# Adapter weight loading, its completion semaphores and the split of the first x tile, moved to chunk granularity

A Trainium2 kernel in raw Bass, reviewed for correctness before it was run.

## The reference

~~~python
import numpy as np
import jax
import jax.numpy as jnp
def _softmax(x, axis=-1):
    return jax.nn.softmax(x, axis=axis)
def _gelu(x):
    return jax.nn.gelu(x, approximate=True)
def _silu(x):
    return jax.nn.silu(x)
def _sigmoid(x):
    return jax.nn.sigmoid(x)
def _layernorm(x, axis=-1, eps=1e-05):
    m = jnp.mean(x, axis=axis, keepdims=True)
    v = jnp.var(x, axis=axis, keepdims=True)
    return (x - m) / jnp.sqrt(v + eps)
def _scatter_add(tgt, idx, src, axis=0):
    return tgt.at[idx].add(src)
def _segment_sum(src, seg, n):
    return jax.ops.segment_sum(src, seg, n)
kernel_name = 'mk_cond_resid_d1_seqx_r8_a8d91d'
def setup_inputs(seed: int=0):
    np.random.seed(seed)
    _w = jnp.asarray
    def _rec_inputs():
        import jax
        import jax.numpy as jnp
        _rk = jax.random.key(seed)
        x = -0.000125 + 0.9999 * jax.random.normal(jax.random.fold_in(_rk, 1), (128, 32, 512), jnp.float32)
        _lenS = 32 - jax.random.randint(jax.random.fold_in(_rk, 7), (128,), 0, max(1, 32 // 4) + 1, jnp.int32)
        _lenS2 = 32 - jax.random.randint(jax.random.fold_in(_rk, 8), (128,), 0, max(1, 32 // 4) + 1, jnp.int32)
        itok_B_3_7 = jax.random.randint(jax.random.fold_in(_rk, 11), (128,), 3, 8, jnp.int32)
        return (x, itok_B_3_7)
    x, itok_B_3_7 = _rec_inputs()
    def _L0_cond_setup():
        import jax, jax.numpy as jnp
        import numpy as np
        MAX_LORAS, OUT, IN = (8, 512, 512)
        B, S = (4, 256)
        key = jax.random.key(seed)
        k1, k2, k3 = jax.random.split(key, 3)
        x = jax.random.normal(k1, (B, S, IN), dtype=jnp.float32)
        weight = jax.random.normal(k2, (MAX_LORAS, OUT, IN), dtype=jnp.float32) * 0.02
        adapter_ids = jax.random.randint(k3, (B,), 0, MAX_LORAS, dtype=jnp.int32)
        return {'x': x, 'weight': weight, 'adapter_ids': adapter_ids}
    _L0_cond_all = _L0_cond_setup()
    _L0_cond_in = {k: v for k, v in _L0_cond_all.items() if k in ('weight',)}
    del _L0_cond_all
    return {'x': x, 'itok_B_3_7': itok_B_3_7, 'L0_cond_weight': _L0_cond_in['weight']}
def reference(x, itok_B_3_7, L0_cond_weight):
    import jax
    import jax.numpy as jnp
    def _L0_cond_ref(x, weight, adapter_ids):
        import jax, jax.numpy as jnp
        import numpy as np
        MAX_LORAS, OUT, IN = (8, 512, 512)
        B, S = (4, 256)
        w = weight[adapter_ids]
        return jnp.einsum('bsi,boi->bso', x, w)
    x = x + _L0_cond_ref(x, L0_cond_weight, itok_B_3_7)
    return x
_drawn_inputs = setup_inputs
def setup_inputs(seed=0):
    import zlib
    import numpy as np
    out = dict(_drawn_inputs(seed))
    spreads = {}
    factors = {}
    for name, (base, spread) in spreads.items():
        noise = np.random.default_rng([zlib.crc32(name.encode()), seed]).standard_normal(out[name].shape)
        drawn = base * np.exp(spread * noise) if base else spread * noise
        out[name] = jnp.asarray(drawn.astype(out[name].dtype))
    for name, factor in factors.items():
        out[name] = (out[name] * factor).astype(out[name].dtype)
    return out
~~~

## The kernel before

This version passed the check below.

~~~python
from contextlib import ExitStack
import numpy as np
import concourse.bass as bass
from concourse import mybir
from concourse.alu_op_type import AluOpType as ALU
B, S, D, ADAPTERS = 128, 32, 512, 8
P = 128
SEQS = P // S
MIN_TILES = B // SEQS
FIRST_TILES = 2
MAX_TILES = FIRST_TILES + (B + (ADAPTERS - 1) * (SEQS - 1)) // SEQS
SLOTS = SEQS * MAX_TILES
CHUNKS = D // P
X_BUFS = 10
XT_BUFS = 4
W_BUFS = 2
NEEDED_FROM = (0, 2, 7, 11, 15, 20, 24, 28)
OUT_BANKS = 4
OUT_BUFS = 8
LEAD = XT_BUFS
TAIL_FROM = 31
PAIR = 2
NEXT_SLOTS = 6 * SEQS
FIRST_ADAPTER = ADAPTERS - 1
FIRST_KEY = 2048
POOL_TILE = 3
WARM = 2 * P
WARM_UPS = (8, 1, 7, 3, 6)
FIRST_ORDER = (("hi", "hi", 0), ("hi", "lo", 0), ("hi", "hi", 1), ("hi", "lo", 1), ("hi", "hi", 2), ("lo", "hi", 0),
               ("lo", "hi", 1), ("lo", "hi", 2), ("hi", "lo", 2), ("hi", "hi", 3), ("lo", "hi", 3), ("hi", "lo", 3))
NO_ROW = B * S
TAIL_SLOTS = SLOTS - SEQS * TAIL_FROM
KEY = ADAPTERS
MAX_KEY = B * KEY + ADAPTERS - 1 + FIRST_KEY
IN_TABLE = "the table is written from slots that the program has counted itself, all below this bound"
def routed_adapter_kernel(nc, x_t, ids, w_t, out):
    f32, f32r, bf16, i32 = (mybir.dt.float32, mybir.dt.float32r, mybir.dt.bfloat16, mybir.dt.int32)
    COPY = mybir.ActivationFunctionType.Copy
    SP_ENGINE, ACT_ENGINE, POOL_ENGINE = mybir.EngineType.SP, mybir.EngineType.Activation, mybir.EngineType.Pool
    out_rows = out.rearrange("b s d -> (b s) d")
    ctx = ExitStack()
    with ctx:
        def sb(name, shape, dt):
            return ctx.enter_context(nc.sbuf_tensor(name, shape, dt))
        def ps(name, shape, dt):
            return ctx.enter_context(nc.psum_tensor(name, shape, dt))
        def sem(name):
            return ctx.enter_context(nc.semaphore(name))
        w_hi = sb("w_hi", [P, ADAPTERS, CHUNKS, D], f32r)
        w_lo = sb("w_lo", [P, ADAPTERS, CHUNKS, D], f32r)
        w_raw = [sb(f"w_raw{n}", [P, CHUNKS, D], f32) for n in range(W_BUFS)]
        x_raw = [sb(f"x_raw{n}", [P, SEQS, CHUNKS, S], f32) for n in range(X_BUFS)]
        xt_hi = [sb(f"xt_hi{n}", [P, CHUNKS, SEQS, S], f32r) for n in range(XT_BUFS)]
        xt_lo = [sb(f"xt_lo{n}", [P, CHUNKS, SEQS, S], f32r) for n in range(XT_BUFS)]
        out_tile = [sb(f"out_tile{n}", [P, D], f32) for n in range(OUT_BUFS)]
        row_of = sb("row_of", [P, MAX_TILES], i32)
        at_of = sb("at_of", [1, SLOTS], i32)
        spare = sb("spare", [1, TAIL_SLOTS], f32)
        seq_to = sb("seq_to", [1, TAIL_SLOTS], i32)
        rank_of_tile = sb("rank_of_tile", [1, MAX_TILES], i32)
        tile_count = sb("tile_count", [1, 1], i32)
        tail_count = sb("tail_count", [1, 1], i32)
        identity = sb("identity", [P, CHUNKS, P], f32)
        earlier = sb("earlier", [P, P], bf16)
        ones = nc.const_aps.tensor(1.0, [P, WARM], bf16)
        own_weight = sb("own_weight", [P, 2 * ADAPTERS], f32)
        adapter_no = sb("adapter_no", [P, 2 * ADAPTERS], f32)
        ids_row = sb("ids_row", [1, B], i32)
        from_end = sb("from_end", [1, B], f32)
        first_from_end = sb("first_from_end", [1, B], f32)
        first_at = sb("first_at", [1, FIRST_TILES * SEQS], i32)
        sum_base = sb("sum_base", [1, 2 * ADAPTERS], bf16)
        least_tiles = sb("least_tiles", [P, ADAPTERS], f32)
        place_no = sb("place_no", [P, SLOTS], f32)
        to_end = sb("to_end", [P, P], bf16)
        row_in_seq = sb("row_in_seq", [P, 1], i32)
        row_base = sb("row_base", [P, 1], f32)
        ids_bf = sb("ids_bf", [1, B], bf16)
        own = sb("own", [P, 2 * ADAPTERS], bf16)
        tiles_i = sb("tiles_i", [P, ADAPTERS], i32)
        sorted_key = sb("sorted_key", [1, ADAPTERS], i32)
        masked = sb("masked", [P, ADAPTERS], f32)
        own_key = sb("own_key", [P, 1], f32)
        own_rank = sb("own_rank", [P, 1], f32)
        own_rank_b = sb("own_rank_b", [P, 1], bf16)
        first_tile = sb("first_tile", [P, 1], f32)
        place = sb("place", [P, 1], f32)
        in_slot = sb("in_slot", [P, SLOTS], bf16)
        tiles_f = sb("tiles_f", [1, 1], f32)
        warm = sb("warm", [1, 1], f32)
        out_ps = [ps(f"out_ps{n}", [P, D], f32) for n in range(OUT_BANKS)]
        earlier_ps = ps("earlier_ps", [P, ADAPTERS + 1], f32)
        slot_ps = ps("slot_ps", [P, SLOTS], f32)
        rank_ps = ps("rank_ps", [1, MAX_TILES], f32)
        warm_ps = ps("warm_ps", [P, WARM], f32)
        count_ps = out_ps[OUT_BANKS - 1]
        sums, keys, counts = (count_ps[:, 0:2 * ADAPTERS], count_ps[:, 0:ADAPTERS], count_ps[:, ADAPTERS:2 * ADAPTERS])
        is_own = own[:, ADAPTERS:2 * ADAPTERS]
        ids_ps = earlier_ps[:, ADAPTERS:ADAPTERS + 1]
        ids_row_loaded = sem("ids_row_loaded")
        ids_cast = sem("ids_cast")
        ids_turned = sem("ids_turned")
        constants_ready = sem("constants_ready")
        identity_clean = sem("identity_clean")
        own_ready = sem("own_ready")
        first_found = sem("first_found")
        earlier_counted = sem("earlier_counted")
        counts_ready = sem("counts_ready")
        ranks_ready = sem("ranks_ready")
        slots_ready = sem("slots_ready")
        slots_summed = sem("slots_summed")
        seqs_ready = sem("seqs_ready")
        rows_ready = sem("rows_ready")
        tables_ready = sem("tables_ready")
        route_step = sem("route_step")
        x_loaded = [sem(f"x_loaded{n}") for n in range(X_BUFS)]
        pool_x_loaded = sem("pool_x_loaded")
        w0_loaded = [sem(f"w0_loaded{c}") for c in range(CHUNKS)]
        w1_loaded = [sem(f"w1_loaded{c}") for c in range(CHUNKS)]
        w_loaded = [sem(f"w_loaded{n}") for n in range(W_BUFS)]
        x0_half_ready = sem("x0_half_ready")
        x_hi_ready = sem("x_hi_ready")
        x_lo_ready = sem("x_lo_ready")
        w0_plus_one = sem("w0_plus_one")
        w_plus_one = sem("w_plus_one")
        w_hi_ready = sem("w_hi_ready")
        w_lo_ready = sem("w_lo_ready")
        product_ready = sem("product_ready")
        out_copied = sem("out_copied")
        stored = [sem(f"stored{n}") for n in range(OUT_BUFS)]
        tail_stored = sem("tail_stored")
        all_stored = sem("all_stored")
        CONSTANTS = {"from_end": 1, "adapter_no": 2, "own_weight": 4, "earlier": 7, "sum_base": 8, "to_end": 9, "place_no": 10,
                     "least_tiles": 12, "row_in_seq": 13, "identity": 14}
        def load_rank_0(eng, chunks):
            for c in chunks:
                eng.dma_start(w_raw[0][:, c, :], w_t[FIRST_ADAPTER, c, :, :]).then_inc(w0_loaded[c], 16)
        def wait_w_loaded(eng, rank, c):
            if rank == 0:
                eng.wait_ge(w0_loaded[c], 16)
            elif rank == 1:
                eng.wait_ge(w1_loaded[c], 16)
            else:
                eng.wait_ge(w_loaded[rank % W_BUFS], 16 * (rank // W_BUFS))
        def weight_steps(t):
            if t == NEEDED_FROM[1] - 1:
                return [(1, c) for c in range(CHUNKS)]
            return [(j, c) for j in range(2, ADAPTERS) for c in range(CHUNKS) if t == NEEDED_FROM[j] - 2 + c // 2]
        def weight_loads(t):
            return [j for j in range(2, ADAPTERS) if t == NEEDED_FROM[j] - 5]
        def add_one(eng, j, chunks):
            diagonal = w_raw[j % W_BUFS][:, :, :].rearrange("p c (k o) -> p (c k) o", o=P)[
                :, chunks.start * (CHUNKS + 1):(chunks.stop - 1) * (CHUNKS + 1) + 1:CHUNKS + 1, :]
            return eng.tensor_tensor(diagonal, diagonal, identity[:, chunks, :], ALU.add)
        def values_of(engine, table, columns, highest):
            _, values = nc.values_load_multi_w_load_instructions(
                table[0:1, columns], engines=[engine], min_val=0, max_val=highest,
                skip_runtime_bounds_check_because=IN_TABLE)
            return values
        def load_x(eng, n, m, b, loaded=None):
            eng.dma_start(x_raw[n][:, m, :, :], x_t[bass.ds(b, 1), :, :, :].rearrange("b p c r -> (b p) c r")
                          ).then_inc(x_loaded[n] if loaded is None else loaded, 16)
        def store(eng, n, m, b):
            eng.dma_start(out[bass.ds(b, 1), :, :].rearrange("b s d -> (b s) d"),
                          out_tile[n][S * m:S * m + S, :]).then_inc(tail_stored, 16)
        def conditional(eng, t, tiles):
            return eng.If(tiles > t)
        block = ctx.enter_context(nc.Block())
        @block.sync
        def _(sp):
            sp.dma_start(ids_row[:, :], ids.rearrange("(o b) -> o b", o=1)).then_inc(ids_row_loaded, 16)
            load_rank_0(sp, (1, 3))
            def load_tile(t, values):
                n = t % X_BUFS
                if t >= X_BUFS:
                    sp.wait_ge(x_lo_ready, t - X_BUFS + 1)
                for m, b in enumerate(values):
                    load_x(sp, n, m, b)
            def load_pair(t):
                values = values_of(SP_ENGINE, at_of, slice(SEQS * t, SEQS * (t + PAIR)), B)
                for i in range(PAIR):
                    load_tile(t + i, values[SEQS * i:SEQS * i + SEQS])
            sp.wait_ge(first_found, 1)
            first = values_of(SP_ENGINE, first_at, slice(0, FIRST_TILES * SEQS), B)
            load_tile(0, first[0:2])
            load_tile(1, first[SEQS:2 * SEQS])
            sp.wait_ge(seqs_ready, 1)
            load_tile(2, values_of(SP_ENGINE, at_of, slice(2 * SEQS, 3 * SEQS), B))
            load_pair(4)
            sp.wait_ge(seqs_ready, 2)
            for t in range(NEXT_SLOTS // SEQS, MIN_TILES, PAIR):
                load_pair(t)
            sp.wait_ge(tables_ready, 2)
            tiles = sp.value_load(tile_count[0:1, 0:1], min_val=MIN_TILES, max_val=MAX_TILES)
            for t in range(MIN_TILES, MAX_TILES):
                with conditional(sp, t, tiles):
                    load_tile(t, values_of(SP_ENGINE, at_of, slice(SEQS * t, SEQS * t + SEQS), B))
            tail = values_of(SP_ENGINE, seq_to, slice(0, TAIL_SLOTS // 2), B + TAIL_SLOTS - 1)
            def store_tile(t):
                sp.wait_ge(out_copied, t + 1)
                for m in range(2):
                    store(sp, t % OUT_BUFS, m, tail[2 * (t - TAIL_FROM) + m])
            for t in range(TAIL_FROM, MIN_TILES):
                store_tile(t)
            for t in range(MIN_TILES, MAX_TILES):
                with conditional(sp, t, tiles):
                    store_tile(t)
            tail_tiles = sp.value_load(tail_count[0:1, 0:1], min_val=MIN_TILES - TAIL_FROM, max_val=MAX_TILES - TAIL_FROM)
            sp.wait_ge(tail_stored, tail_tiles * (16 * SEQS))
            sp.sem_inc(all_stored, 1)
        @block.gpsimd
        def _(pool):
            def iota(out_, pattern, base, per_partition):
                nc.gpsimd.iota(out_, pattern, base=base, channel_multiplier=per_partition,
                               allow_small_or_imprecise_dtypes=True).then_inc(constants_ready, 1)
            iota(from_end[:, :], [[-1, B]], B, 0)
            iota(adapter_no[:, :], [[0, 2], [1, ADAPTERS]], 0, 0)
            nc.gpsimd.memset(own_weight[:, 0:ADAPTERS], float(KEY)).then_inc(constants_ready, 1)
            nc.gpsimd.memset(own_weight[:, ADAPTERS:2 * ADAPTERS], 1.0).then_inc(constants_ready, 1)
            iota(sum_base[:, 0:ADAPTERS], [[1, ADAPTERS]], 0, 0)
            nc.gpsimd.memset(sum_base[:, ADAPTERS:2 * ADAPTERS], 1.5).then_inc(constants_ready, 1)
            nc.gpsimd.affine_select(out=earlier[:, :], in_=ones[:, 0:P], compare_op=ALU.is_ge, fill=0.0,
                                    base=-1, pattern=[[1, P]], channel_multiplier=-1).then_inc(constants_ready, 1)
            pool.wait_ge(constants_ready, CONSTANTS["earlier"])
            nc.gpsimd.memset(sum_base[:, FIRST_ADAPTER:FIRST_ADAPTER + 1], float(FIRST_KEY)).then_inc(constants_ready, 1)
            iota(to_end[:, :], [[0, P]], B, -1)
            iota(place_no[:, :], [[1, SLOTS]], 0, 0)
            nc.gpsimd.memset(least_tiles[:, :], 0.0).then_inc(constants_ready, 1)
            pool.wait_ge(constants_ready, CONSTANTS["least_tiles"] - 1)
            nc.gpsimd.memset(least_tiles[:, FIRST_ADAPTER:FIRST_ADAPTER + 1], float(FIRST_TILES)).then_inc(constants_ready, 1)
            nc.gpsimd.iota(row_in_seq[:, :], [[0, 1]], base=0, channel_multiplier=1).then_inc(constants_ready, 1)
            nc.gpsimd.memset(identity[:, :, :], 0.0).then_inc(identity_clean, 1)
            pool.wait_ge(identity_clean, 1)
            nc.gpsimd.affine_select(out=identity[:, :, :], in_=identity[:, :, :], compare_op=ALU.not_equal, fill=1.0,
                                    base=0, pattern=[[0, CHUNKS], [-1, P]], channel_multiplier=1).then_inc(constants_ready, 1)
            pool.wait_ge(constants_ready, CONSTANTS["identity"])
            for c in range(CHUNKS):
                wait_w_loaded(pool, 0, c)
                add_one(nc.gpsimd, 0, slice(c, c + 1)).then_inc(w0_plus_one, 1)
            pool.wait_ge(seqs_ready, 1)
            for m, b in enumerate(values_of(POOL_ENGINE, at_of, slice(POOL_TILE * SEQS, (POOL_TILE + 1) * SEQS), B)):
                load_x(pool, POOL_TILE, m, b, pool_x_loaded)
            pool.wait_ge(rows_ready, 1)
            for t in range(TAIL_FROM):
                n = t % OUT_BUFS
                pool.wait_ge(out_copied, t + 1)
                nc.gpsimd.indirect_dma_start(
                    out=out_rows, out_offset=bass.IndirectOffsetOnAxis(ap=row_of[:, t:t + 1], axis=0),
                    in_=out_tile[n][:, :], in_offset=None,
                    bounds_check=NO_ROW - 1, oob_is_err=False).then_inc(stored[n], 16)
            for n in range(OUT_BUFS):
                pool.wait_ge(stored[n], 16 * ((TAIL_FROM - 1 - n) // OUT_BUFS + 1))
        @block.scalar
        def _(act):
            nc.scalar.activation(warm[:, :], ones[0:1, 0:1], COPY)
            load_rank_0(act, (0, 2))
            act.wait_ge(first_found, 1)
            for m, b in enumerate(values_of(ACT_ENGINE, first_at, slice(2, SEQS), B)):
                load_x(act, 0, m + 2, b)
            def load_rank_1(a, c):
                act.dma_start(w_raw[1][:, c, :], w_t[bass.ds(a, 1), c, :, :].rearrange("a p o -> (a p) o")
                              ).then_inc(w1_loaded[c], 16)
            def load_rank(j):
                n = j % W_BUFS
                k = act.value_load(sorted_key[0:1, j:j + 1], min_val=0, max_val=MAX_KEY)
                act.wait_ge(w_lo_ready, (j - W_BUFS) * CHUNKS + CHUNKS)
                act.dma_start(w_raw[n][:, :, :], w_t[bass.ds(k & (KEY - 1), 1), :, :, :].rearrange("a c p o -> p (a c) o"),
                              cond=k >= KEY, max_dma_last_dim=4 * D).then_inc(w_loaded[n], 16)
            def x_hi_part(t, chunks):
                return nc.scalar.activation(xt_hi[t % XT_BUFS][:, chunks, :, :],
                                            x_raw[t % X_BUFS][:, :, chunks, :].rearrange("p m c r -> p c m r"), COPY)
            def split_x(t):
                if t == POOL_TILE:
                    act.wait_ge(pool_x_loaded, 16 * SEQS)
                else:
                    by_pool = t % X_BUFS == POOL_TILE
                    act.wait_ge(x_loaded[t % X_BUFS], 16 * SEQS * (t // X_BUFS + (not by_pool)))
                if t >= XT_BUFS:
                    act.wait_ge(product_ready, t - XT_BUFS + 1)
                if t == 0:
                    x_hi_part(t, slice(0, CHUNKS // 2)).then_inc(x0_half_ready, 1)
                    x_hi_part(t, slice(CHUNKS // 2, CHUNKS)).then_inc(x_hi_ready, 1)
                else:
                    x_hi_part(t, slice(0, CHUNKS)).then_inc(x_hi_ready, 1)
            def split_weight(j, c):
                if j == 0:
                    act.wait_ge(w0_plus_one, c + 1)
                else:
                    act.wait_ge(w_plus_one, c + 1 if j == 1 else CHUNKS + j - 1)
                nc.scalar.activation(w_hi[:, j, c, :], w_raw[j % W_BUFS][:, c, :], COPY).then_inc(w_hi_ready, 1)
            def copy_out(t):
                n = t % OUT_BUFS
                act.wait_ge(product_ready, t + 1)
                if t >= OUT_BUFS:
                    act.wait_ge(stored[n], 16 * (t // OUT_BUFS))
                nc.scalar.activation(out_tile[n][:, :], out_ps[t % OUT_BANKS][:, :], COPY).then_inc(out_copied, 1)
            def copy_out_and_store(t):
                copy_out(t)
                act.wait_ge(out_copied, t + 1)
                for m in range(2):
                    store(act, t % OUT_BUFS, m + 2, tail[2 * (t - TAIL_FROM) + m])
            split_weight(0, 0)
            split_weight(0, 1)
            split_x(0)
            split_weight(0, 2)
            split_weight(0, 3)
            split_x(1)
            act.wait_ge(ranks_ready, 1)
            second = act.value_load(sorted_key[0:1, 1:2], min_val=0, max_val=MAX_KEY) & (KEY - 1)
            load_rank_1(second, 0)
            split_x(2)
            load_rank_1(second, 1)
            load_rank_1(second, 2)
            split_x(3)
            load_rank_1(second, 3)
            for t in range(MIN_TILES - LEAD):
                copy_out(t)
                split_x(t + LEAD)
                for j, c in weight_steps(t):
                    split_weight(j, c)
                for j in weight_loads(t):
                    load_rank(j)
            act.wait_ge(tables_ready, 2)
            tiles = act.value_load(tile_count[0:1, 0:1], min_val=MIN_TILES, max_val=MAX_TILES)
            tail = values_of(ACT_ENGINE, seq_to, slice(TAIL_SLOTS // 2, TAIL_SLOTS), B + TAIL_SLOTS - 1)
            for t in range(MIN_TILES - LEAD, MAX_TILES):
                if t < TAIL_FROM:
                    copy_out(t)
                elif t < MIN_TILES:
                    copy_out_and_store(t)
                else:
                    with conditional(act, t, tiles):
                        copy_out_and_store(t)
                if t + LEAD < MAX_TILES:
                    with conditional(act, t + LEAD, tiles):
                        split_x(t + LEAD)
        @block.vector
        def _(dve):
            steps = [0]
            def link(ins):
                steps[0] += 1
                ins.then_inc(route_step, 1)
                dve.wait_ge(route_step, steps[0])
            first, rest = slice(FIRST_TILES * SEQS, NEXT_SLOTS), slice(NEXT_SLOTS, SLOTS)
            dve.wait_ge(constants_ready, CONSTANTS["from_end"])
            dve.wait_ge(ids_row_loaded, 16)
            nc.vector.scalar_tensor_tensor(out=first_from_end[:, :], in0=ids_row[:, :], scalar=float(FIRST_ADAPTER),
                                           in1=from_end[:, :], op0=ALU.is_equal, op1=ALU.mult).then_inc(route_step, 1)
            nc.vector.tensor_copy(ids_bf[:, :], ids_row[:, :]).then_inc(ids_cast, 1)
            steps[0] += 1
            dve.wait_ge(route_step, steps[0])
            nc.vector.max(first_at[:, :], first_from_end[:, :]).then_inc(first_found, 1)
            dve.wait_ge(constants_ready, CONSTANTS["own_weight"])
            dve.wait_ge(ids_turned, 1)
            nc.vector.scalar_tensor_tensor(out=own[:, :], in0=adapter_no[:, :], scalar=ids_ps, in1=own_weight[:, :],
                                           op0=ALU.is_equal, op1=ALU.mult).then_inc(own_ready, 1)
            dve.wait_ge(counts_ready, 1)
            nc.vector.tensor_tensor_reduce(out=masked[:, :], in0=keys, in1=is_own, scale=1.0,
                                           scalar=0.0, op0=ALU.mult, op1=ALU.add, accum_out=own_key[:, 0:1]
                                           ).then_inc(route_step, 1)
            dve.wait_ge(constants_ready, CONSTANTS["least_tiles"])
            nc.vector.scalar_tensor_tensor(out=tiles_i[:, :], in0=counts, scalar=1.0 / SEQS, in1=least_tiles[:, :],
                                           op0=ALU.mult, op1=ALU.max).then_inc(route_step, 1)
            steps[0] += 2
            dve.wait_ge(route_step, steps[0])
            nc.vector.scalar_tensor_tensor(out=masked[:, :], in0=keys, scalar=own_key[:, 0:1], in1=tiles_i[:, :],
                                           op0=ALU.is_gt, op1=ALU.mult, accum_out=first_tile[:, 0:1]
                                           ).then_inc(route_step, 1)
            steps[0] += 1
            dve.wait_ge(route_step, steps[0])
            dve.wait_ge(earlier_counted, 1)
            link(nc.vector.tensor_tensor_reduce(out=masked[:, :], in0=earlier_ps[:, 0:ADAPTERS], in1=is_own,
                                                scale=1.0 / SEQS, scalar=first_tile[:, 0:1], op0=ALU.mult, op1=ALU.add,
                                                accum_out=place[:, 0:1]))
            nc.vector.tensor_scalar(in_slot[:, :], place_no[:, :], 1.0 / SEQS, place[:, 0:1], ALU.mult, ALU.is_equal
                                    ).then_inc(slots_ready, 1)
            link(nc.vector.tensor_scalar(masked[:, :], keys, own_key[:, 0:1], None, ALU.is_gt))
            link(nc.vector.tensor_reduce(out=own_rank[:, :], in_=masked[:, :], axis=mybir.AxisListType.X, op=ALU.add))
            nc.vector.tensor_copy(own_rank_b[:, :], own_rank[:, :]).then_inc(slots_ready, 1)
            dve.wait_ge(slots_summed, 1)
            nc.vector.tensor_copy(at_of[0:1, first], slot_ps[0:1, first]).then_inc(seqs_ready, 1)
            def split_weight(j, c):
                dve.wait_ge(w_hi_ready, j * CHUNKS + c + 1)
                nc.vector.tensor_tensor(w_lo[:, j, c, :], w_raw[j % W_BUFS][:, c, :], w_hi[:, j, c, :].bitcast(f32),
                                        ALU.subtract).then_inc(w_lo_ready, 1)
            def split_x(t):
                dve.wait_ge(x_hi_ready, t + 1)
                nc.vector.tensor_tensor(xt_lo[t % XT_BUFS][:, :, :, :],
                                        x_raw[t % X_BUFS][:, :, :, :].rearrange("p m c r -> p c m r"),
                                        xt_hi[t % XT_BUFS][:, :, :, :].bitcast(f32), ALU.subtract).then_inc(x_lo_ready, 1)
            split_weight(0, 0)
            split_weight(0, 1)
            split_x(0)
            split_weight(0, 2)
            split_weight(0, 3)
            nc.vector.max(sorted_key[0:1, :], keys[0:1, :]).then_inc(ranks_ready, 1)
            nc.vector.tensor_copy(at_of[0:1, rest], slot_ps[0:1, rest]).then_inc(seqs_ready, 1)
            dve.wait_ge(slots_summed, 2)
            nc.vector.tensor_copy(rank_of_tile[0:1, :], rank_ps[:, :]).then_inc(tables_ready, 1)
            split_x(1)
            link(nc.vector.tensor_scalar(row_in_seq[:, :], row_in_seq[:, :], S - 1, None, ALU.bitwise_and))
            link(nc.vector.tensor_scalar(row_base[:, :], row_in_seq[:, :], float(NO_ROW), None, ALU.add))
            by_place = slot_ps[:, :].rearrange("p (t m) -> p m t", m=SEQS)
            for m in range(SEQS):
                rows = slice(S * m, S * m + S)
                last = nc.vector.tensor_scalar(row_of[rows, :], by_place[rows, m, :], -float(S),
                                               row_base[rows, 0:1], ALU.mult, ALU.add)
            last.then_inc(rows_ready, 1)
            split_x(2)
            tail = slice(SLOTS - TAIL_SLOTS, SLOTS)
            link(nc.vector.scalar_tensor_tensor(out=spare[0:1, :], in0=slot_ps[0:1, tail], scalar=0.0,
                                                in1=place_no[0:1, 0:TAIL_SLOTS], op0=ALU.is_equal, op1=ALU.mult))
            link(nc.vector.tensor_scalar(spare[0:1, :], spare[0:1, :], float(B), None, ALU.add))
            by_half = seq_to[0:1, :].rearrange("o (h t m) -> o t h m", h=2, m=SEQS // 2)
            link(nc.vector.tensor_tensor(by_half, spare[0:1, :].rearrange("o (t h m) -> o t h m", h=2, m=SEQS // 2),
                                         slot_ps[0:1, tail].rearrange("o (t h m) -> o t h m", h=2, m=SEQS // 2), ALU.subtract))
            link(nc.vector.tensor_reduce(out=tiles_f[0:1, :], in_=tiles_i[0:1, :], axis=mybir.AxisListType.X, op=ALU.add))
            link(nc.vector.tensor_scalar(tail_count[0:1, :], tiles_f[0:1, :], -float(TAIL_FROM), None, ALU.add))
            nc.vector.tensor_copy(tile_count[0:1, :], tiles_f[0:1, :]).then_inc(tables_ready, 1)
            split_x(3)
            for t in range(MIN_TILES - LEAD):
                split_x(t + LEAD)
                for j, c in weight_steps(t):
                    if j == 1 and c == 0:
                        for k in range(CHUNKS):
                            wait_w_loaded(dve, j, k)
                            add_one(nc.vector, j, slice(k, k + 1)).then_inc(w_plus_one, 1)
                    elif c == 0:
                        wait_w_loaded(dve, j, c)
                        add_one(nc.vector, j, slice(0, CHUNKS)).then_inc(w_plus_one, 1)
                    split_weight(j, c)
            dve.wait_ge(tables_ready, 2)
            tiles = dve.value_load(tile_count[0:1, 0:1], min_val=MIN_TILES, max_val=MAX_TILES)
            for t in range(MIN_TILES, MAX_TILES):
                with conditional(dve, t, tiles):
                    split_x(t)
        @block.tensor
        def _(pe):
            def keep_warm(count):
                for _ in range(count):
                    nc.tensor.matmul(warm_ps[:, :], ones[:, 0:P], ones[:, :], start=True, stop=True)
            keep_warm(WARM_UPS[0])
            pe.wait_ge(ids_cast, 1)
            nc.tensor.matmul(ids_ps, ids_bf[:, :], ones[0:1, 0:1], start=True, stop=True).then_inc(ids_turned, 1)
            pe.wait_ge(constants_ready, CONSTANTS["to_end"])
            nc.tensor.matmul(sums, ones[0:1, 0:P], sum_base[:, :], start=True, stop=False)
            keep_warm(WARM_UPS[1])
            pe.wait_ge(own_ready, 1)
            nc.tensor.matmul(sums, ones[:, 0:P], own[:, :], start=False, stop=True).then_inc(counts_ready, 1)
            nc.tensor.matmul(earlier_ps[:, 0:ADAPTERS], earlier[:, :], is_own, start=True, stop=True).then_inc(earlier_counted, 1)
            keep_warm(WARM_UPS[2])
            pe.wait_ge(slots_ready, 1)
            nc.tensor.matmul(slot_ps[:, :], to_end[:, :], in_slot[:, :], start=True, stop=True).then_inc(slots_summed, 1)
            keep_warm(WARM_UPS[3])
            pe.wait_ge(slots_ready, 2)
            nc.tensor.matmul(rank_ps[:, :], own_rank_b[:, :], in_slot[:, :].rearrange("b (t m) -> b m t", m=SEQS)[:, 0, :],
                             start=True, stop=True).then_inc(slots_summed, 1)
            keep_warm(WARM_UPS[4])
            def multiply(t, rank):
                n, k = t % OUT_BANKS, t % XT_BUFS
                lefts, rights = {"hi": xt_hi, "lo": xt_lo}, {"hi": w_hi, "lo": w_lo}
                def product(left, right, c, start, stop):
                    return nc.tensor.matmul(out_ps[n][:, :], lefts[left][k][:, c, :, :].rearrange("p m r -> p (m r)"),
                                            rights[right][:, bass.ds(rank, 1), c, :].rearrange("p a o -> p (a o)"),
                                            start=start, stop=stop)
                if t == 0:
                    for i, (left, right, c) in enumerate(FIRST_ORDER):
                        if right == "lo":
                            pe.wait_ge(w_lo_ready, c + 1)
                        elif left == "hi":
                            pe.wait_ge(w_hi_ready, c + 1)
                            if c == 0:
                                pe.wait_ge(x0_half_ready, 1)
                            elif c == CHUNKS // 2:
                                pe.wait_ge(x_hi_ready, 1)
                        elif c == 0:
                            pe.wait_ge(x_lo_ready, 1)
                        last = product(left, right, c, i == 0, i == len(FIRST_ORDER) - 1)
                    last.then_inc(product_ready, 1)
                    return
                if t >= OUT_BANKS:
                    pe.wait_ge(out_copied, t - OUT_BANKS + 1)
                elif t == OUT_BANKS - 1:
                    pe.wait_ge(ranks_ready, 1)
                pe.wait_ge(w_lo_ready, rank * CHUNKS + CHUNKS)
                pe.wait_ge(x_hi_ready, t + 1)
                for c in range(CHUNKS):
                    product("hi", "hi", c, c == 0, False)
                    product("hi", "lo", c, False, False)
                pe.wait_ge(x_lo_ready, t + 1)
                for c in range(CHUNKS):
                    last = product("lo", "hi", c, False, c == CHUNKS - 1)
                last.then_inc(product_ready, 1)
            def rank_of(t):
                return pe.value_load(rank_of_tile[0:1, t:t + 1], min_val=0, max_val=ADAPTERS - 1)
            multiply(0, 0)
            for t in range(1, FIRST_TILES):
                multiply(t, 0)
            pe.wait_ge(tables_ready, 1)
            for t in range(FIRST_TILES, MIN_TILES):
                multiply(t, rank_of(t))
            pe.wait_ge(tables_ready, 2)
            tiles = pe.value_load(tile_count[0:1, 0:1], min_val=MIN_TILES, max_val=MAX_TILES)
            for t in range(MIN_TILES, MAX_TILES):
                with conditional(pe, t, tiles):
                    multiply(t, rank_of(t))
def kernel(**inputs):
    import concourse.bacc as bacc
    from concourse.bass_utils import run_bass_kernel_spmd
    x = np.asarray(inputs["x"])
    weight = np.asarray(inputs["L0_cond_weight"])
    x_t = np.zeros((B + 1, P, CHUNKS, S), x.dtype)
    x_t[1:] = x.reshape(B, S, CHUNKS, P).transpose(0, 3, 2, 1)[::-1]
    w_t = np.ascontiguousarray(weight.reshape(ADAPTERS, D, CHUNKS, P).transpose(0, 2, 3, 1))
    arrays = {"in_x": x_t, "in_ids": np.ascontiguousarray(inputs["itok_B_3_7"]), "in_weight": w_t}
    nc = bacc.Bacc("TRN2", target_bir_lowering=False, num_devices=1)
    args = [nc.dram_tensor(name, a.shape, mybir.dt.from_np(a.dtype), kind="ExternalInput").ap()
            for name, a in arrays.items()]
    out = nc.dram_tensor("out", (B + TAIL_SLOTS, S, D), mybir.dt.float32, kind="ExternalOutput").ap()
    routed_adapter_kernel(nc, *args, out)
    result = run_bass_kernel_spmd(nc, [arrays], core_ids=[0])
    return np.asarray(result.results[0]["out"])[:B]
~~~

## The change

The kernel streams each adapter's weight in four chunks of 128 input rows. This version loads ranks 2 to 7 one chunk per tile step instead of as one 1 MiB transfer, so that weight traffic no longer arrives in bursts between the x loads. One grid of semaphores, `w_loaded[n][c]`, replaces three separate sets, and the identity is added to two chunks at a time as they land. The rank 1 loads are spread between the first x splits, and the first product needs only chunk 0 of the first x tile.

~~~diff
--- before.py
+++ after.py
@@ -114,12 +114,10 @@
         tables_ready = sem("tables_ready")
         route_step = sem("route_step")
         x_loaded = [sem(f"x_loaded{n}") for n in range(X_BUFS)]
         pool_x_loaded = sem("pool_x_loaded")
-        w0_loaded = [sem(f"w0_loaded{c}") for c in range(CHUNKS)]
-        w1_loaded = [sem(f"w1_loaded{c}") for c in range(CHUNKS)]
-        w_loaded = [sem(f"w_loaded{n}") for n in range(W_BUFS)]
-        x0_half_ready = sem("x0_half_ready")
+        w_loaded = [[sem(f"w_loaded{n}_{c}") for c in range(CHUNKS)] for n in range(W_BUFS)]
+        x0_part_ready = sem("x0_part_ready")
         x_hi_ready = sem("x_hi_ready")
         x_lo_ready = sem("x_lo_ready")
         w0_plus_one = sem("w0_plus_one")
         w_plus_one = sem("w_plus_one")
@@ -133,22 +131,17 @@
         CONSTANTS = {"from_end": 1, "adapter_no": 2, "own_weight": 4, "earlier": 7, "sum_base": 8, "to_end": 9, "place_no": 10,
                      "least_tiles": 12, "row_in_seq": 13, "identity": 14}
         def load_rank_0(eng, chunks):
             for c in chunks:
-                eng.dma_start(w_raw[0][:, c, :], w_t[FIRST_ADAPTER, c, :, :]).then_inc(w0_loaded[c], 16)
+                eng.dma_start(w_raw[0][:, c, :], w_t[FIRST_ADAPTER, c, :, :]).then_inc(w_loaded[0][c], 16)
         def wait_w_loaded(eng, rank, c):
-            if rank == 0:
-                eng.wait_ge(w0_loaded[c], 16)
-            elif rank == 1:
-                eng.wait_ge(w1_loaded[c], 16)
-            else:
-                eng.wait_ge(w_loaded[rank % W_BUFS], 16 * (rank // W_BUFS))
+            eng.wait_ge(w_loaded[rank % W_BUFS][c], 16 * (rank // W_BUFS + 1))
         def weight_steps(t):
             if t == NEEDED_FROM[1] - 1:
                 return [(1, c) for c in range(CHUNKS)]
             return [(j, c) for j in range(2, ADAPTERS) for c in range(CHUNKS) if t == NEEDED_FROM[j] - 2 + c // 2]
         def weight_loads(t):
-            return [j for j in range(2, ADAPTERS) if t == NEEDED_FROM[j] - 5]
+            return [(j, c) for j in range(2, ADAPTERS) for c in range(CHUNKS) if t == NEEDED_FROM[j] - 6 + c]
         def add_one(eng, j, chunks):
             diagonal = w_raw[j % W_BUFS][:, :, :].rearrange("p c (k o) -> p (c k) o", o=P)[
                 :, chunks.start * (CHUNKS + 1):(chunks.stop - 1) * (CHUNKS + 1) + 1:CHUNKS + 1, :]
             return eng.tensor_tensor(diagonal, diagonal, identity[:, chunks, :], ALU.add)
@@ -258,15 +251,14 @@
             for m, b in enumerate(values_of(ACT_ENGINE, first_at, slice(2, SEQS), B)):
                 load_x(act, 0, m + 2, b)
             def load_rank_1(a, c):
                 act.dma_start(w_raw[1][:, c, :], w_t[bass.ds(a, 1), c, :, :].rearrange("a p o -> (a p) o")
-                              ).then_inc(w1_loaded[c], 16)
-            def load_rank(j):
+                              ).then_inc(w_loaded[1][c], 16)
+            def load_chunk(j, c, key):
                 n = j % W_BUFS
-                k = act.value_load(sorted_key[0:1, j:j + 1], min_val=0, max_val=MAX_KEY)
-                act.wait_ge(w_lo_ready, (j - W_BUFS) * CHUNKS + CHUNKS)
-                act.dma_start(w_raw[n][:, :, :], w_t[bass.ds(k & (KEY - 1), 1), :, :, :].rearrange("a c p o -> p (a c) o"),
-                              cond=k >= KEY, max_dma_last_dim=4 * D).then_inc(w_loaded[n], 16)
+                act.wait_ge(w_lo_ready, (j - W_BUFS) * CHUNKS + c + 1)
+                act.dma_start(w_raw[n][:, c, :], w_t[bass.ds(key & (KEY - 1), 1), c, :, :].rearrange("a p o -> (a p) o"),
+                              cond=key >= KEY).then_inc(w_loaded[n][c], 16)
             def x_hi_part(t, chunks):
                 return nc.scalar.activation(xt_hi[t % XT_BUFS][:, chunks, :, :],
                                             x_raw[t % X_BUFS][:, :, chunks, :].rearrange("p m c r -> p c m r"), COPY)
             def split_x(t):
@@ -277,17 +269,17 @@
                     act.wait_ge(x_loaded[t % X_BUFS], 16 * SEQS * (t // X_BUFS + (not by_pool)))
                 if t >= XT_BUFS:
                     act.wait_ge(product_ready, t - XT_BUFS + 1)
                 if t == 0:
-                    x_hi_part(t, slice(0, CHUNKS // 2)).then_inc(x0_half_ready, 1)
-                    x_hi_part(t, slice(CHUNKS // 2, CHUNKS)).then_inc(x_hi_ready, 1)
+                    x_hi_part(t, slice(0, 1)).then_inc(x0_part_ready, 1)
+                    x_hi_part(t, slice(1, CHUNKS)).then_inc(x_hi_ready, 1)
                 else:
                     x_hi_part(t, slice(0, CHUNKS)).then_inc(x_hi_ready, 1)
             def split_weight(j, c):
                 if j == 0:
                     act.wait_ge(w0_plus_one, c + 1)
                 else:
-                    act.wait_ge(w_plus_one, c + 1 if j == 1 else CHUNKS + j - 1)
+                    act.wait_ge(w_plus_one, c + 1 if j == 1 else CHUNKS + 2 * (j - 2) + c // 2 + 1)
                 nc.scalar.activation(w_hi[:, j, c, :], w_raw[j % W_BUFS][:, c, :], COPY).then_inc(w_hi_ready, 1)
             def copy_out(t):
                 n = t % OUT_BUFS
                 act.wait_ge(product_ready, t + 1)
@@ -306,21 +298,25 @@
             split_weight(0, 3)
             split_x(1)
             act.wait_ge(ranks_ready, 1)
             second = act.value_load(sorted_key[0:1, 1:2], min_val=0, max_val=MAX_KEY) & (KEY - 1)
+            split_x(2)
             load_rank_1(second, 0)
-            split_x(2)
+            split_x(3)
             load_rank_1(second, 1)
-            load_rank_1(second, 2)
-            split_x(3)
-            load_rank_1(second, 3)
             for t in range(MIN_TILES - LEAD):
                 copy_out(t)
+                if t == 0:
+                    load_rank_1(second, 2)
                 split_x(t + LEAD)
+                if t == 0:
+                    load_rank_1(second, 3)
                 for j, c in weight_steps(t):
                     split_weight(j, c)
-                for j in weight_loads(t):
-                    load_rank(j)
+                for j, c in weight_loads(t):
+                    if c == 0:
+                        key = act.value_load(sorted_key[0:1, j:j + 1], min_val=0, max_val=MAX_KEY)
+                    load_chunk(j, c, key)
             act.wait_ge(tables_ready, 2)
             tiles = act.value_load(tile_count[0:1, 0:1], min_val=MIN_TILES, max_val=MAX_TILES)
             tail = values_of(ACT_ENGINE, seq_to, slice(TAIL_SLOTS // 2, TAIL_SLOTS), B + TAIL_SLOTS - 1)
             for t in range(MIN_TILES - LEAD, MAX_TILES):
@@ -424,11 +420,12 @@
                     if j == 1 and c == 0:
                         for k in range(CHUNKS):
                             wait_w_loaded(dve, j, k)
                             add_one(nc.vector, j, slice(k, k + 1)).then_inc(w_plus_one, 1)
-                    elif c == 0:
+                    elif j > 1 and c % 2 == 0:
                         wait_w_loaded(dve, j, c)
-                        add_one(nc.vector, j, slice(0, CHUNKS)).then_inc(w_plus_one, 1)
+                        wait_w_loaded(dve, j, c + 1)
+                        add_one(nc.vector, j, slice(c, c + 2)).then_inc(w_plus_one, 1)
                     split_weight(j, c)
             dve.wait_ge(tables_ready, 2)
             tiles = dve.value_load(tile_count[0:1, 0:1], min_val=MIN_TILES, max_val=MAX_TILES)
             for t in range(MIN_TILES, MAX_TILES):
@@ -469,10 +466,10 @@
                             pe.wait_ge(w_lo_ready, c + 1)
                         elif left == "hi":
                             pe.wait_ge(w_hi_ready, c + 1)
                             if c == 0:
-                                pe.wait_ge(x0_half_ready, 1)
-                            elif c == CHUNKS // 2:
+                                pe.wait_ge(x0_part_ready, 1)
+                            elif c == 1:
                                 pe.wait_ge(x_hi_ready, 1)
                         elif c == 0:
                             pe.wait_ge(x_lo_ready, 1)
                         last = product(left, right, c, i == 0, i == len(FIRST_ORDER) - 1)
~~~

## The check

The check is the build for the chip, then a run in the instruction-level simulator with its race detector on. The run must end, and the outputs must be finite and agree with the reference within bounds. The ways it can end:

A. it passes
B. a data race: two accesses to the same memory (SBUF, PSUM or DRAM) that nothing orders, a PSUM bank conflict among them
C. a semaphore race: a wait that different increments can meet, or an increment or clear that is not ordered with a wait and can change what the wait sees
D. deadlock or hang: instructions wait on each other for ever, whether the build finds the cycle, the simulator stops, or the run times out
E. NaN or inf turns up in an output or on the way
F. wrong values: finite, but they differ from the reference by more than the check allows
G. a read of memory that was never written or still holds another tile's data, or an access out of bounds
H. the build refuses the kernel: no space, an operand or instruction that the hardware rules do not allow, or a check of the builder such as low-precision accumulation
I. the chip stops the program with an error

## The review, before the run

**Completion counts on `w_loaded[n][c]`.** Buffer 0 serves ranks 0, 2, 4, 6 and buffer 1 serves 1, 3, 5, 7. Each chunk semaphore therefore receives 16 four times. `16 * (rank // W_BUFS + 1)` gives 16, 32, 48, 64 for both parities, which matches. Rank 0 chunks 1 and 3 are loaded by SP and later ranks by ACT, so two HWDGE queues share a semaphore. `x_loaded[0]` and `tail_stored` already do that.

Only one load per semaphore is in flight. The next load waits for `w_lo_ready`, which follows the earlier load's wait through add, hi split and lo split.

**Skipped loads.** Ids lie in 3..7, so ranks 5 to 7 have keys below 8 and `cond=key >= KEY` is false. The earlier version also waited for those ranks, so a skipped transfer must still increment. The new form relies on the same behaviour, per chunk.

**Reuse of `w_raw`.** `load_chunk` waits for `(j - W_BUFS) * CHUNKS + c + 1`, the lo split of the same chunk two ranks earlier. That DVE instruction waited for `w_hi_ready`, which followed the add. All three users of the chunk are finished, and the other chunks are disjoint.

**Load schedule.** `NEEDED_FROM[j] - 6 + c` gives:
- rank 2 at t=1..4, rank 3 at 5..8, rank 4 at 9..12;
- rank 5 at 14..17, rank 6 at 18..21, rank 7 at 22..25.

All are inside `range(28)` and no two ranks overlap. The one Python name `key` is therefore never overwritten before its chunk 3, and ACT makes no other `value_load` in between. `second` is finished at t=0, before the first `key` at t=1.

The splits happen at t=5/6, 9/10, 13/14, 18/19, 22/23 and 26/27, always after the loads are issued. Rank 4's load at t=9..12 needs rank 2's lo parts from t=5/6, and later ranks have similar slack. No cycle appears.

**`w_plus_one`.** DVE increments four times for rank 1, then twice per rank. ACT waits for `CHUNKS + 2 * (j - 2) + c // 2 + 1`. This gives 5 and 6 for rank 2, 7 and 8 for rank 3, and 15 and 16 for rank 7. These are the exact totals.

**Diagonal slices.** `slice(0, 2)` selects blocks 0:6:5, that is 0 and 5. `slice(2, 4)` selects 10:16:5, that is 10 and 15. Chunk c's diagonal block is 5c, so both are right, and the shape matches `identity[:, chunks, :]`. The first pair ends at element 768, below chunk 2's start at 1024, so it cannot touch loads of chunks 2 and 3 still in flight. DVE waits for both c and c+1 first.

**Rank 1.** Its loads are issued before ACT's t=1 step. Chunks 2 and 3 sit behind `copy_out(0)`, which needs only product 0 and so only rank 0. DVE waits for them at t=1. The order closes.

**First x tile.** ACT writes chunk 0, then chunks 1 to 3. PE waits for `x0_part_ready` at (hi, hi, 0) and for `x_hi_ready` at (hi, hi, 1). Every later hi product in `FIRST_ORDER` comes after that. DVE's `split_x(0)` waits only for `x_hi_ready`, raised by the later ACT instruction, and the halved version relied on the same in-order completion.

**Build.** All uses of the removed names are replaced. The semaphore count falls by two. The chunk transfer has the shape and dynamic index of `load_rank_1`, with the `cond` already in use. `slice(0, 1)` only adds a dimension of size one.

**Numerics and PSUM.** The hi/lo products, start/stop flags and banks are unchanged.

The place that deserves the least trust is `key`, now held in a register over four tile steps and used for four conditional transfers. Nothing found overwrites it.

A 91%, B 2%, C 2%, D 2%, E 0.5%, F 1%, G 0.5%, H 1%, I 0%.

Forecast: A.

## The result

The version passed the check. It also gave the right result on a Trainium2 chip.

## Why

**One load per chunk semaphore.** The riskiest merge puts loads of every rank of one buffer on the same `w_loaded[n][c]`. Each semaphore takes 16 from each of four ranks. The waits `16 * (rank // W_BUFS + 1)` are 16, 32, 48 and 64.

A total can mislead if the next load starts before the last one has landed. For chunk c the chain is:
- the load, then the wait before `add_one`;
- the add, signalled through `w0_plus_one` or `w_plus_one`;
- the ACT copy, signalled through `w_hi_ready`;
- the DVE subtraction, signalled through `w_lo_ready`;
- ACT's `act.wait_ge(w_lo_ready, (j - W_BUFS) * CHUNKS + c + 1)` before the next load of that chunk.

The same chain protects the bytes of `w_raw`, since all three users of the chunk have finished. Had the old target `16 * (rank // W_BUFS)` been kept, rank 2 would have waited for 16. Rank 0 had already supplied that, so the add could have run beside the transfer (not run).

**The adds by pairs.** DVE increments `w_plus_one` four times for rank 1 and twice for each later rank. ACT waits for `CHUNKS + 2 * (j - 2) + c // 2 + 1`, which is 5 and 6 for rank 2 and 15 and 16 for rank 7. With the old `CHUNKS + j - 1`, chunks 2 and 3 of rank 2 would have waited for 5, which the first pair's add alone meets. For rank 3 the target would have been 6, which rank 2 had already reached (not run).

**What an add touches.** `add_one` with `slice(0, 2)` takes blocks 0 and 5 of 128 elements, and with `slice(2, 4)` blocks 10 and 15. The first pair ends before element 768, and chunk 2 starts at 1024. A chunk still arriving is therefore untouched. Both chunks of the pair are covered by `wait_w_loaded(dve, j, c)` and `wait_w_loaded(dve, j, c + 1)`. Without the second wait, the add could meet chunk c + 1 in flight (not run).

**Schedule.** The loads of rank 2 are issued at t=1 to 4 and those of rank 7 at t=22 to 25, all inside `range(MIN_TILES - LEAD)`, which is 28 trips. The spans of two ranks never overlap, so the Python name `key` serves one rank at a time. ACT issues every chunk of ranks 2 to 7 at an earlier t than the one at which DVE waits for it, and those of rank 1 in its prologue or at t=0, while DVE waits for them at t=1. The lo parts that a load waits for also lie at earlier trips, or in the prologue for rank 2. None of these waits points forward.

**Skipped transfers.** Ids are drawn from 3 to 7, so adapters 0, 1 and 2 have no sequences and their keys are below 8. They fill ranks 5 to 7, where `cond=key >= KEY` is false. DVE still waits for 48 or 64 there. The run ended, so a skipped transfer does raise its semaphore in the simulator, and the right result on the chip shows it there too.

**First x tile.** PE waits for `x0_part_ready` at ("hi", "hi", 0) and for `x_hi_ready` at ("hi", "hi", 1). All products on chunks 1 to 3 follow in `FIRST_ORDER`. Leaving the second wait at `CHUNKS // 2` would have let the product on chunk 1 start before its x part was written (not run).

**Not settled.** No run with a wait removed is shown, so which waits bind in practice is unknown. No timings are shown, so whether the spread of loads is faster is unknown as well.

## On a chip

A simulator pass alone is no proof for a chip. The page "DMA: Bandwidth & Descriptors" of the Trainium skill says that two transfers in flight on one semaphore can satisfy a wait before the first has landed. The code keeps one load in flight on each `w_loaded[n][c]`, and this version also gave the right result on a chip.

## The review in hindsight

The forecast was right. The step that decided it was the one on completion counts, joined to reuse: "The next load waits for `w_lo_ready`, which follows the earlier load's wait through add, hi split and lo split." This closes both the semaphore race and the overwrite of `w_raw`. The numbers for `w_plus_one`, the diagonal blocks and the load trips, with the paragraphs on rank 1 and the first x tile, closed the other changed places.

The paragraph on skipped loads rested on the earlier version having passed with the same condition and with waits for the same ranks. That was sound, because the same ranks were skipped there and waited for.

The place given the least trust, `key` held over four tile steps, held as the review traced it. It could have added that `second` is likewise a loaded value used after later instructions in the earlier version.

## What to carry to other kernels

When one transfer is cut into chunks, recount every semaphore whose number of increments changed, and compute each wait's target for the first and last trip. When separate semaphores are merged, look for the chain that makes the next load wait until the last load's waiter has passed. For work done on groups of chunks, check the extent of the access against the chunks still in flight, and that every chunk of the group has been waited for. For a transfer that may be skipped, check whether its increment still comes.
